# A change to a kernel

A Trainium2 kernel in raw Bass. Each change is traced through the code before it is run; then its result is given, and at the end why.

## The inputs

From the reference program:

~~~python
kernel_name = 'mk_seq_preln_d1_jaxref_r8_b1a0a3'
~~~

The reference program's inputs, by name, type and shape:

~~~text
L0_attn_x: float32 [2, 1024, 128]
L0_attn_W_kv: float32 [128, 32]
L0_attn_g_kv: float32 [32]
L0_attn_W_kdec: float32 [32, 128]
L0_attn_W_vdec: float32 [32, 128]
L0_attn_W_q: float32 [128, 64]
L0_attn_W_qdec: float32 [64, 128]
L0_attn_W_krope: float32 [128, 512]
L0_attn_W_qrope: float32 [64, 512]
L0_attn_W_o: float32 [128, 128]
L0_ffn_router_w: float32 [8, 128]
L0_ffn_gate_w: float32 [8, 352, 128]
L0_ffn_up_w: float32 [8, 352, 128]
L0_ffn_down_w: float32 [8, 128, 352]
~~~

## The kernel

This version passes the check below. Parts that the changes do not touch are left out, as marked.

~~~python
from contextlib import ExitStack
import numpy as np
import concourse.bass as bass
from concourse import mybir
F32 = mybir.dt.float32
F32R = mybir.dt.float32r
I32 = mybir.dt.int32
ALU = mybir.AluOpType
ACT = mybir.ActivationFunctionType
X = mybir.AxisListType.X
P = 128
B, T, D = 2, 1024, 128
NT = B * T // P
TB = T // P
H, DH, R = 16, 8, 32
RKV, RQ = 32, 64
HG = 4
G = H // HG
UNITS = B * G
CH = 512
NC = T // CH
KT = CH // P
VW = DH + 1
QK = 3 * (R + DH)
SCALE = float(1.0 / np.sqrt(np.float32(DH + R)))
NEG = -3.0e38
DIAG = [CH - P * d for d in range(KT)]
PCOLS = [c * KT * CH + sum(DIAG) for c in range(NC)]
def p_off(c, kt):
    return kt * CH if kt < c * KT else c * KT * CH + sum(DIAG[:kt - c * KT])
WORK = [KT, 2 * KT]
def before(c, j):
    return c * HG * WORK[0] + j * WORK[c]
PER_UNIT = HG * sum(WORK)
ITEMS = NC * HG
SLOTS = PER_UNIT // ITEMS
LEAD = 2 * SLOTS + 1
SCORES = [[(0,), (1,), (), (2,), (3,), ()], [(0, 1), (2,), (3,), (4, 5), (6,), (7,)]]
def chunk_of(n):
    for m in range(ITEMS):
        c, j = m // HG, m % HG
        if n < before(c, j) + WORK[c]:
            return m, n - before(c, j)
def plan(s, k):
    n = LEAD + SLOTS * s + k
    nxt, n = n >= PER_UNIT, n % PER_UNIT
    last = n - 2 if n >= 2 else n - 2 + PER_UNIT
    m, i = chunk_of(last)
    turned = m if i == WORK[m // HG] - 1 else None
    return nxt, n, turned, nxt and n >= 2
PRODUCTS = {(q // 2, 3 * (q % 2)): q for q in range(8)}
QUADS = sum(WORK)
E, I = 8, 352
IT = [P, P, I - 2 * P]
GU = 2 * I
TN = (2 * T - E) // P + E
ROW = D + 2
STEPS = 32
SBUF, SBUF_END = 16512, 229344
FREE = 6
XCUT = 16
YSPLIT = 5
FILL = [0, 8, 16, TN]
LOADS = [[(0, 2), (2, 6), (6, 11), (11, 16), (16, TN)], [(0, 2), (2, 6), (6, 14), (14, TN)]]
SLOT_TAB = P + TB * E + E + E * E + TB + TN * (E - 1) + TB * E + 2 * TB
def block_kernel(nc, x, w_qkv, w_kdec, w_vdec, w_qdec, g_kv, w_kr, w_qr, cosT, sinT, w_o, router, gate_up, down,
                 slot_tab, empty, out):
    con = nc.dram_tensor("content", (6, DH * H, B * T), F32, kind="Internal").ap()
    attn = nc.dram_tensor("attn", (P, NT, H * DH), F32, kind="Internal").ap()
    y1_d = nc.dram_tensor("mid", (P, TB, D), F32, kind="Internal").ap()
    xs_d = [nc.dram_tensor(f"slot_x{b}", (TN * P, ROW), F32, kind="Internal").ap() for b in range(B)]
    yc_d = [nc.dram_tensor(f"slot_y{b}", (2 * T + TN * P, D), F32, kind="Internal").ap() for b in range(B)]
    with ExitStack() as ctx:
        def sb(name, shape, dt=F32):
            return ctx.enter_context(nc.sbuf_tensor(name, shape, dt))
        def sem(name):
            return ctx.enter_context(nc.semaphore(name))
        home, top = {}, [SBUF]
        def sb(name, shape, dt=F32, at=None):
            size = 4 * int(np.prod(shape[1:]))
            if at is None:
                at = top[0]
                top[0] += (size + 31) // 32 * 32
            home[name] = at, at + size
            assert at + size <= SBUF_END, (name, at + size)
            return nc.alloc_sbuf_tensor_at(name, shape, dt, offset=at)
        def inside(what, *where):
            assert home[where[0]][0] <= home[what][0] and home[what][1] <= home[where[-1]][1], (what, where, home[what])
# ... lines 89 to 92 left out
        mask = sb("mask", [P, CH])
        ident = sb("ident", [P, P])
        gkv = sb("gkv", [P, 1])
        stack = [sb(f"stack{p}", [P, 2, HG, T], F32R) for p in range(2)]
        qs, ks = [s[:, 0, :, :] for s in stack], [s[:, 1, :, :] for s in stack]
# ... lines 98 to 107 left out
        m4 = sb("m4", [P, HG, KT])
        mrow = sb("mrow", [KT, 2, P], F32R)
# ... lines 110 to 132 left out
        at = home["qcT"][0]
# ... lines 134 to 147 left out
        at = home["xs_b"][1] + 31 & ~31
# ... lines 149 to 163 left out
        yc = [sb(f"yc_{b}", [P, 2 * TB, D], at=home["y1_0"][1] + 8 * T * b) for b in range(B)]
        inside("yc_1", "probs1")
        attT, x2T = [r1[:, :], attT1[:, :]], [r1[:, :], x2T1[:, :]]
        x1 = [xe0[:, :, 0:D], y1_c[:, :, :]]
        rest = [0]
        def part(n):
            rest[0] += n
            return tab[:, rest[0] - n:rest[0]]
        tri, base = part(P), part(TB * E + E)
        lower = part(E * E).rearrange("p (e f) -> p e f", f=E)
        full = part(TB)
        tile_n = part(TN * (E - 1)).rearrange("p (n e) -> p n e", e=E - 1)
        rev = part(TB * E).rearrange("p (t e) -> p t e", e=E)
        token = part(2 * TB).rearrange("p (k t o) -> p k t o", k=2, o=1)
        bank = [ctx.enter_context(nc.psum_tensor(f"bank{i}", [P, CH], F32)) for i in range(8)]
        MX, ST = bank[0:2], bank[2:5]
        PV, MT, WK = bank[5], bank[6], bank[7]
        GB, UB, XB, YB, HB = bank[0:2], bank[2:4], bank[4], bank[5], bank[6]
        ld_x = [sem(f"ld_x{i}") for i in range(4)]
        ld_w = sem("ld_w")
        ld_tab = sem("ld_tab")
        consts = sem("consts")
        gscaled = sem("gscaled")
        bnd = sem("bnd")
        mvd = sem("mvd")
        rsd = sem("rsd")
        rrd = sem("rrd")
        rbd = sem("rbd")
        xnd = sem("xnd")
        tpd = sem("tpd")
        xnTd = sem("xnTd")
        qkvd = sem("qkvd")
# ... lines 196 to 207 left out
        conh = sem("conh")
        conl = sem("conl")
        vpd = sem("vpd")
        vsd = sem("vsd")
# ... lines 212 to 226 left out
        mx_read = sem("mx_read")
        mt_done = sem("mt_done")
        mrow_ok = sem("mrow_ok")
        st_done = sem("st_done")
        exp_done = sem("exp_done")
# ... lines 232 to 285 left out
        at = NT * D
        wqkv, wkd, wvd, wqd, ones = [flat[:, at + P * i:at + P * i + n]
                                     for i, n in enumerate((RQ + RKV, H * DH, H * DH, H * DH, RKV))]
        wqd = wqd[0:RQ, :]
        at += 5 * P
# ... lines 291 to 295 left out
        xn = flat[:, 0:4 * CH].rearrange("p (t c) -> p t c", c=D)
        kvc = flat[:, 4 * CH:8 * CH]
        kvq = flat[:, 8 * CH:12 * CH]
        krb = flat[:, 12 * CH:13 * CH]
        kvn = flat[:, 16 * CH:20 * CH]
        con_h = [[flat[:, (20 + 2 * a + i) * CH:(21 + 2 * a + i) * CH] for i in range(2)] for a in range(2)]
        con_l = [[flat[:, (2 * a + i) * CH:(2 * a + i + 1) * CH] for i in range(2)] for a in range(2)]
        con_bank = [[bank[4 + i] for i in range(4)], [bank[i] for i in range(4)]]
        val_bank = [bank[4], bank[5], bank[0], bank[1]]
        def wait(eng, s, v):
            if v > 0:
                eng.wait_ge(s, v)
        def xs_tile(n):
            b, n = divmod(n, TN)
            return xs_c[:, n, :] if b else xs_a[:, n, :] if n < XCUT else xs_b[:, n - XCUT, :]
        def pv_before(u):
            return QUADS * u - 2 * KT if u > 0 else 0
        @block.sync
        def _(sp):
            for i in range(4):
                sp.dma_start(xs[:, 4 * i:4 * i + 4, :], x[:, 4 * i:4 * i + 4, :]).then_inc(ld_x[i], 16)
            sp.dma_start(wqkv[:, :], w_qkv).then_inc(ld_w, 16)
            sp.dma_start(wkd[RQ:RQ + RKV, :], w_kdec).then_inc(ld_w, 16)
            sp.dma_start(wvd[RQ:RQ + RKV, :], w_vdec).then_inc(ld_w, 16)
            sp.dma_start(wqd[:, :], w_qdec).then_inc(ld_w, 16)
            sp.dma_start(gkv[RQ:RQ + RKV, :], g_kv).then_inc(ld_w, 16)
            sp.dma_start(cos[:, :], cosT).then_inc(ld_tab, 16)
            sp.dma_start(sin[:, :], sinT).then_inc(ld_tab, 16)
            def load_rot(v):
                g = v % G
                sp.dma_start(wkr[:, :, :], w_kr[:, :, g * P:g * P + P]).then_inc(ld_wr, 16)
                sp.dma_start(wqr[:, :, :], w_qr[:, :, g * P:g * P + P]).then_inc(ld_wr, 16)
            load_rot(0)
            def load_latents(i):
                sp.wait_ge(qcl_ok, i + 1)
                c = slice(CH * i, CH * i + CH)
                sp.dma_start(qcT[RQ:2 * RQ, c].bitcast(F32), qcl[:, c]).then_inc(ld_qc[i // NC], 16)
            load_latents(0)
            load_latents(1)
            def store_content(i):
                for a in range(2):
                    sp.wait_ge(conl, 2 * i + a + 1)
                    high_rows = (con[0:3:2], con[3:5])[a][:, :, CH * i:CH * i + CH].rearrange("k p t -> p k t")
                    sp.dma_start(high_rows, con_h[a][i % 2].rearrange("p (o t) -> p o t", o=1)
                                 .to_broadcast([P, 2, CH])).then_inc(con_st[a], 16)
                    sp.dma_start(con[(1, 5)[a], :, CH * i:CH * i + CH], con_l[a][i % 2]).then_inc(con_st[a], 16)
            def load_content(v):
                p, b, g = v % 2, v // G, v % G
                wait(sp, st_done, PER_UNIT * (v - 1))
                for a in range(2):
                    sp.wait_ge(con_st[a], 64 * (b + 1))
                    if v < 2:
                        sp.wait_ge(ks_ones, v + 1)
                    src = con[3 * a:3 * a + 3, :, T * b:T * b + T].rearrange("k (d h) t -> (k d) h t", h=H)
                    sp.dma_start((ks, qs)[a][p][3 * R:QK, :, :].bitcast(F32),
                                 src[:, g * HG:g * HG + HG, :]).then_inc(ld_con[p], 16)
            def load_rotary(v, j, a):
                p = v % 2
                if j == 0:
                    sp.wait_ge(l_ready, 4 * v + 2 * a + 2)
                for k, lo in enumerate(([0, 1, 0], [0, 0, 1])[a]):
                    sp.dma_start((ks, qs)[a][p][R * k:R * k + R, j, :].bitcast(F32),
                                 rot[a][lo][R * j:R * j + R, :].bitcast(F32)).then_inc(ld_stk[p][j], 16)
            def store_att(v, c):
                b, g = v // G, v % G
                sp.wait_ge(att_ok, 2 * v + c + 1)
                sp.dma_start(attn[:, TB * b + KT * c:TB * b + KT * c + KT, g * (HG * DH):(g + 1) * (HG * DH)],
                             att[:, c, :, :]).then_inc(att_st[c], 16)
# ... lines 364 to 377 left out
            def load_slots(b, i):
                lo, hi = LOADS[b][i]
                dst = xs_c[:, lo:hi, :] if b else xs_a[:, lo:hi, :] if hi <= XCUT else xs_b[:, lo - XCUT:hi - XCUT, :]
                sp.dma_start(dst, xs_d[b][P * lo:P * hi, :].rearrange("(n p) h -> p n h", p=P))\
                  .then_inc(ld_xs[b][i], 16)
            for u in range(UNITS):
                last = u == UNITS - 1
                for s in range(ITEMS):
# ... lines 386 to 390 left out
                    for h in range(2):
                        n = 2 * s + h - 5
                        if 0 <= n < 2 * HG and not last:
                            wait(sp, st_done, PER_UNIT * u + before(s // HG, s % HG) + h * WORK[s // HG] // 2)
                            load_rotary(u + 1, n % HG, n // HG)
                    if s in (5, 7) and u > 0:
# ... lines 397 to 420 left out
                    if (u, s) == (UNITS - 1, 0):
                        sp.wait_ge(st_done, PER_UNIT * u)
                        for e in range(E):
                            sp.dma_start(gu_in[:, GU * e:GU * e + GU], gate_up[:, GU * e:GU * e + GU])\
# ... lines 425 to 462 left out
        def _(pool):
            pool.memset(ident[:, :], 0.0).then_inc(consts, 1)
            pool.memset(mask[:, :], 0.0).then_inc(consts, 1)
            pool.wait_ge(consts, 2)
# ... lines 467 to 475 left out
            for p in range(2):
                if p:
                    pool.wait_ge(ks_ones, p)
                pool.memset(ks[p][96:P, :, :].bitcast(F32), 1.0).then_inc(ks_ones, 1)
            pool.wait_ge(ks_ones, 2)
            def rotary_sum(v, i):
                pool.wait_ge(wk_free, 8 * v + 2 * i + 2)
                pool.tensor_tensor(out=t1[:, i % 3, :], in0=t1[:, i % 3, :], in1=t2[:, :],
                                   op=ALU.add).then_inc(s_ready, 1)
            def rotary_low(v, i):
                a, c = i // 2, i % 2
                pool.wait_ge(h_ready, 4 * v + i + 1)
                pool.tensor_tensor(out=rot[a][1][:, CH * c:CH * c + CH], in0=t1[:, i % 3, :],
                                   in1=rot[a][0][:, CH * c:CH * c + CH].bitcast(F32),
                                   op=ALU.subtract).then_inc(l_ready, 1)
            def low_weights(v):
                pool.wait_ge(wqh_ok, v + 1)
                pool.tensor_tensor(out=wql[:, :, :], in0=wqr[0:RQ, :, :], in1=wqh[0:RQ, :, :].bitcast(F32),
                                   op=ALU.subtract).then_inc(wql_ok, 1)
            def low_latents(i):
                c = slice(CH * i, CH * i + CH)
                pool.wait_ge(qch_ok, i + 1)
                pool.wait_ge(qcd, i + 1)
                pool.tensor_tensor(out=qcl[:, c].bitcast(F32R), in0=qcf[:, c], in1=qcT[0:RQ, c].bitcast(F32),
                                   op=ALU.subtract).then_inc(qcl_ok, 1)
# ... lines 501 to 509 left out
            def number(k):
                col = xe0[:, :, D:D + 1].bitcast(I32)
                if k == 0:
                    pool.wait_ge(ld_tab2, 16)
                    pool.wait_ge(pv_done, QUADS * G)
                else:
                    pool.wait_ge(scattered, 16 * TB)
                pool.tensor_copy(col, token[:, k, :, :]).then_inc(token_ok, 1)
                pool.wait_ge(route, 12)
                pool.tensor_copy(xe0[:, :, D + 1:ROW], w12[:, 0, k, :].rearrange("p (t o) -> p t o", o=1)).then_inc(token_ok, 1)
            def to_slots(b, k, t):
                pool.wait_ge(route, STEPS * b + 28)
                if b == 0:
                    pool.wait_ge(filled, 16 * 6)
                    pool.wait_ge(token_ok, 2 * k + 2)
                else:
                    pool.wait_ge(xe_ok, 4)
                n = TB * k + t
                pool.indirect_dma_start(
                    out=xs_d[b][:, :], out_offset=bass.IndirectOffsetOnAxis(ap=slot_i[:, b, n:n + 1], axis=0),
                    in_=xe1[:, k, t, :] if b else xe0[:, t, :], in_offset=None).then_inc(scattered, 16)
            def to_tokens(n):
                b = n // TN
                pool.wait_ge(y_ok, n + 1)
                pool.indirect_dma_start(
                    out=yc_d[b][:, :],
                    out_offset=bass.IndirectOffsetOnAxis(ap=xs_tile(n)[:, D:D + 1].bitcast(I32), axis=0),
                    in_=ys[:, n, :], in_offset=None).then_inc(spread[b], 16)
            for u in range(UNITS):
                last = u == UNITS - 1
                for s in range(ITEMS):
# ... lines 541 to 543 left out
                    for d in range(-1, KT):
# ... lines 545 to 551 left out
                        kt = c * KT + d
                        pool.wait_ge(exp_done, PER_UNIT * u + before(c, j) + kt + 1)
                        tri_p = probs[c][:, j, p_off(c, kt):p_off(c, kt) + P]
                        pool.affine_select(out=tri_p, in_=tri_p, compare_op=ALU.is_ge, fill=0.0, base=0,
# ... lines 556 to 573 left out
        def _(act):
# ... lines 575 to 579 left out
            for i in range(4):
                act.wait_ge(tpd, i + 1)
                act.activation(xnT[:, CH * i:CH * i + CH], bank[i][:, :], ACT.Copy).then_inc(xnTd, 1)
            def high_weights(v):
                act.wait_ge(ld_wr, 32 * (v + 1))
                act.activation(wqh[:, :, :], wqr[:, :, :], ACT.Copy).then_inc(wqh_ok, 1)
            high_weights(0)
            for i in range(4):
                act.wait_ge(qkvd, i + 1)
                act.activation(kvc[RQ:RQ + RKV, CH * i:CH * i + CH], bank[4 + i][RQ:RQ + RKV, :],
                               ACT.Copy).then_inc(kvcd, 1)
                act.activation(kvq[RQ:RQ + RKV, CH * i:CH * i + CH], bank[4 + i][RQ:RQ + RKV, :],
                               ACT.Square).then_inc(kvcd, 1)
                act.activation(qcT[0:RQ, CH * i:CH * i + CH], bank[4 + i][0:RQ, :], ACT.Copy).then_inc(qch_ok, 1)
                act.activation(qcf[:, CH * i:CH * i + CH], bank[4 + i][0:RQ, :], ACT.Copy).then_inc(qcd, 1)
            act.wait_ge(msd, 1)
            act.activation(krs[:, :], bank[4][:, 0:NT], ACT.Sqrt, bias=eps[:, 1:2]).then_inc(kr_in, 1)
            def high(v, i):
                a, c = i // 2, i % 2
                act.wait_ge(s_ready, 4 * v + i + 1)
                if v > 0:
                    for j in range(HG):
                        act.wait_ge(ld_stk[(v - 1) % 2][j], 96 * ((v + 1) // 2))
                act.activation(rot[a][0][:, CH * c:CH * c + CH], t1[:, i % 3, :], ACT.Copy).then_inc(h_ready, 1)
            def content_high(i):
                for a in range(2):
                    act.wait_ge(cond, 2 * i + a + 1)
                    if i == 2:
                        act.wait_ge(con_st[a], 64)
                    act.activation(con_h[a][i % 2].bitcast(F32R), con_bank[a][i][:, :], ACT.Copy).then_inc(conh, 1)
            high(0, 0)
            high(0, 1)
            content_high(0)
            high(0, 2)
            content_high(1)
            high(0, 3)
            for i in range(4):
                act.wait_ge(vpd, i + 1)
                act.activation(vals[:, KT * i:KT * i + KT, :, 0:DH],
                               val_bank[i][:, :].rearrange("p (t h d) -> p t h d", t=KT, h=H),
                               ACT.Copy).then_inc(vsd, 4)
            content_high(2)
            content_high(3)
            high_weights(1)
            def max_copy(v, m):
                act.wait_ge(mt_done, 8 * v + m + 1)
                wait(act, ld_m[(m - 2) % HG], 32 * v + 16 * (m // HG) + (16 if m % HG >= 2 else 0))
                act.activation(mrow[:, m % 2, :], MT[0:KT, 0:P], ACT.Copy, scale=-1.0).then_inc(mrow_ok, 1)
            def max_row(v, m):
                c, j = m // HG, m % HG
                act.wait_ge(mrow_ok, 8 * v + m + 1)
                act.dma_start(qs[v % 2][QK:QK + 1, j, CH * c:CH * c + CH].bitcast(F32),
                              mrow[:, j % 2, :].bitcast(F32)).then_inc(ld_m[j], 16)
            def weigh(u, c, j, kt):
                k = PER_UNIT * u + before(c, j) + kt
                d = kt - c * KT
                width = CH if d < 0 else DIAG[d]
                at = P if d == KT - 1 else 0
                act.wait_ge(st_done, k + 1)
                if u > 0:
                    act.wait_ge(pv_done, (pv_before(u) - KT if c == 0 else pv_before(u)) + kt + 1)
                act.activation(probs[c][:, j, p_off(c, kt):p_off(c, kt) + width],
                               ST[(before(c, j) + kt) % len(ST)][:, at:at + width], ACT.Exp,
                               scale=SCALE).then_inc(exp_done, 1)
            def pv_copy(v, c):
                act.wait_ge(pv_done, QUADS * v + (QUADS if c else KT))
                wait(act, sums_done, 2 * v + c - 1)
                act.activation(oT[:, c, :], PV[:, :], ACT.Copy).then_inc(pv_read, 1)
            def turned_att(i):
                act.wait_ge(at_turned, i + 1)
                c = i % NC
                act.activation(attT[i // NC][:, CH * c:CH * c + CH], WK[:, :], ACT.Copy).then_inc(attT_ok, 1)
            def turned_x(i):
                act.wait_ge(x_turned, i + 1)
                c = i % NC
                act.activation(x2T[i // NC][:, CH * c:CH * c + CH], (UB[1] if i == 2 else WK)[:, :],
                               ACT.Copy).then_inc(x2T_ok, 1)
            def root(i):
                rows = slice(KT * (i % NC), KT * (i % NC) + KT)
                act.wait_ge(mv_ok, KT * i + KT)
                act.activation(rstd2[:, rows], mv2[:, rows, 1], ACT.Sqrt, bias=eps[:, 0:1]).then_inc(sq_ok, 1)
            def exps(b):
                act.wait_ge(route, STEPS * b + 2)
                act.activation(pr[:, :, :], lg[:, :, :], ACT.Exp).then_inc(exp_ok, 1)
            def expert_high(e):
                c = slice(GU * e, GU * e + GU)
                act.wait_ge(ld_gu[e], 16)
                if e == 0:
                    for j in range(HG):
                        act.wait_ge(ld_stk[1][j], 96 * (UNITS // 2))
                    act.wait_ge(l_ready, 4 * UNITS)
                act.activation(gu_h[:, c], gu_in[:, c], ACT.Copy).then_inc(guh_ok, 1)
            for m in range((LEAD - 2) // KT):
                max_copy(0, m)
                max_row(0, m)
            for b in range(B):
                act.wait_ge(ld_qc[b], 16 * NC)
            for u in range(UNITS):
                last = u == UNITS - 1
                for s in range(ITEMS):
                    c, j = s // HG, s % HG
                    if s == HG and u == 0:
                        for a in range(2):
                            act.wait_ge(con_st[a], 128)
                    if s == HG and u > 0:
                        pv_copy(u - 1, 1)
                    for k in range(SLOTS):
                        for kt in SCORES[c][k]:
                            weigh(u, c, j, kt)
                        for ago in (2, 1):
                            at, k0 = divmod(SLOTS * s + k - ago, SLOTS)
                            if at < 0 and u == 0:
                                continue
                            _, _, m, nxt = plan(at, k0)
                            if m is not None and not (nxt and last):
                                if ago == 2:
                                    max_row(u + 1 if nxt else u, m)
                                else:
                                    max_copy(u + 1 if nxt else u, m)
                        if (s, k) == (6, 2) and u < UNITS - 2:
                            high_weights(u + 2)
                        i = {(1, 3): 0, (2, 3): 1, (3, 3): 2, (4, 2): 3}.get((s, k))
                        if i is not None and not last:
                            high(u + 1, i)
                        if (u, s, k) == (G, 7, 3):
                            turned_att(0)
                        if (u, s, k) == (G + 1, 0, 0):
                            turned_att(1)
                        if (u, s, k) == (G + 1, 5, 4):
# ... lines 709 to 714 left out
                        if (u, s, k) == (FREE, 0, 4):
                            exps(0)
                        if last and k == 5:
                            expert_high(s)
                    if s == ITEMS - 1:
                        pv_copy(u, 0)
            turned_att(2)
            pv_copy(UNITS - 1, 1)
            root(2)
            def x_high(n):
                act.wait_ge(xt_done, n + 1)
                if n >= 2:
                    act.wait_ge(u_full, n - 1)
                act.activation(xh[:, n % 2, :], XB[:, 0:P], ACT.Copy).then_inc(xh_ok, 1)
            def silu(n):
                act.wait_ge(g_full, n + 1)
                if n >= 2:
                    act.wait_ge(hid_ok, n - 1)
                act.activation(sg[:, n % 2, :], GB[n % 2][:, 0:I], ACT.Silu).then_inc(silu_ok, 1)
            def turned(n):
                act.wait_ge(ht_done, n + 1)
                if n >= 2:
                    act.wait_ge(y_full, n - 1)
                act.activation(hT[:, n % 2, 0:2 * P], HB[:, 0:2 * P], ACT.Copy).then_inc(ht_ok, 1)
                act.activation(hT[0:IT[2], n % 2, 2 * P:3 * P], HB[0:IT[2], 2 * P:3 * P], ACT.Copy).then_inc(ht_ok, 1)
            x_high(0)
            turned_x(2)
# ... lines 742 to 756 left out
        def _(dve):
# ... lines 758 to 776 left out
            def rotate(v, q, src):
                i, k = q // 2, q % 2
                c = i % 2
                dst, tab_r = ((t1[:, i % 3, :], cos), (t2[:, :], sin))[k]
                dve.wait_ge(wk_full, 8 * v + q + 1)
                if k == 0:
                    wait(dve, l_ready, 4 * v + (0, -2, -1, 1)[i])
                else:
                    wait(dve, s_ready, 4 * v + i)
                dve.tensor_tensor(out=dst, in0=src[:, :], in1=tab_r[:, CH * c:CH * c + CH],
                                  op=ALU.mult).then_inc(wk_free, 1)
# ... lines 788 to 801 left out
            def content_low(i):
                for a in range(2):
                    dve.wait_ge(conh, 2 * i + a + 1)
                    dve.tensor_tensor(out=con_l[a][i % 2].bitcast(F32R), in0=con_bank[a][i][:, :],
                                      in1=con_h[a][i % 2], op=ALU.subtract).then_inc(conl, 1)
            for q in range(4, 8):
                rotate(0, q, bank[q % 4])
            for i in range(4):
                content_low(i)
            dve.wait_ge(vsd, NT)
            dve.memset(PV[:, :], 0.0).then_inc(ks_ones, 1)
            def row_max(u, m, k):
                c, j = m // HG, m % HG
                n = before(c, j) + k
                count = PER_UNIT * u + n
                t, whole = (k // 2, k % 2 == 0) if c else (k, False)
                width = P * (t + 1)
                dve.wait_ge(mx_done, count + 1)
                if k == 0:
                    wait(dve, mt_done, 8 * u + m - 3)
                if whole:
                    dve.tensor_reduce(m4[:, j, t:t + 1], MX[n % len(MX)][:, :], X, ALU.max).then_inc(mx_read, 1)
                    return
                if c:
                    dve.wait_ge(mx_read, count)
                at = MX[n % len(MX)][:, 0:width]
                dve.tensor_tensor_reduce(at, at, mask[:, CH - width:CH], 1.0, m4[:, j, t:t + 1] if c else NEG,
                                         ALU.add, ALU.max, m4[:, j, t:t + 1]).then_inc(mx_read, 1)
            def normalise(v, c):
                o = WK[:, :].rearrange("p (t j v) -> p t j v", t=KT, j=HG)
                n = 2 * v + c
                dve.wait_ge(sums_done, n + 1)
                wait(dve, att_ok, n)
                dve.reciprocal(rec[:, :, :], o[:, :, :, DH]).then_inc(rec_ok, 1)
                dve.wait_ge(rec_ok, n + 1)
                if v < UNITS - 1:
                    wait(dve, att_st[c], 16 * v)
                    dst = att[:, c, :, :]
                else:
# ... lines 841 to 844 left out
            def bc(v):
                return v.rearrange("p (t o) -> p t o", o=1).to_broadcast([P, TB, E])
            def bc_row(v, n):
                return v.rearrange("p (o e) -> p o e", o=1).to_broadcast([P, n, v.shape[1]])
# ... lines 849 to 863 left out
            def mix(b):
# ... lines 865 to 943 left out
                dve.wait_ge(o_turned, b + 1)
                dve.tensor_reduce(tot[0:TB * E, :], WK[0:TB * E, 0:P], X, ALU.add).then_inc(route, 1)
                yield
                dve.wait_ge(route, done + 18)
# ... lines 948 to 993 left out
            def beats(stage, n):
                for _ in range(n):
                    next(stage, None)
            def expert_low(e):
                c = slice(GU * e, GU * e + GU)
                dve.wait_ge(guh_ok, e + 1)
                dve.tensor_tensor(out=gu_l[:, c], in0=gu_in[:, c], in1=gu_h[:, c].bitcast(F32),
                                  op=ALU.subtract).then_inc(gul_ok, 1)
            for n in range(LEAD):
                m, k = chunk_of(n)
                row_max(0, m, k)
            first = mix(0)
            BEATS = {(G + 1, 4, 1): 1, (G + 1, 4, 2): 1, (G + 1, 4, 4): 1, (G + 1, 4, 5): 1, (G + 1, 5, 0): 1,
                     (G + 1, 5, 1): 1, (G + 1, 5, 5): 1, (G + 1, 6, 0): 1, (G + 1, 6, 2): 1, (G + 1, 6, 4): 2,
                     (G + 1, 7, 0): 1,
                     (G + 2, 0, 2): 2, (G + 2, 0, 5): 1, (G + 2, 1, 0): 2, (G + 2, 1, 1): 2, (G + 2, 1, 2): 2,
                     (G + 2, 1, 4): 2, (G + 2, 1, 5): 2, (G + 2, 2, 0): 1, (G + 2, 2, 1): 2, (G + 2, 2, 2): 1,
                     (G + 2, 2, 5): 2, (G + 2, 3, 5): 2, (G + 2, 4, 0): 2, (G + 2, 4, 1): 2, (G + 2, 4, 2): 2,
                     (G + 2, 4, 4): 2, (G + 2, 4, 5): 2, (G + 2, 5, 0): 1}
            for u in range(UNITS):
                last = u == UNITS - 1
                for s in range(ITEMS):
                    for k in range(SLOTS):
                        nxt, n, _, _ = plan(s, k)
                        if not (nxt and last):
                            m, i = chunk_of(n)
                            row_max(u + 1 if nxt else u, m, i)
                        q = PRODUCTS.get((s, k))
                        if q is not None and not last:
                            rotate(u + 1, q, WK)
                        if k == 3 and s in (4, 5) and u > 0:
                            normalise(u - 1, s - 4)
                        beats(first, BEATS.get((u, s, k), 0))
                        if last and k == 5 and s > 0:
                            expert_low(s - 1)
            expert_low(E - 1)
            second = mix(1)
            normalise(UNITS - 1, 0)
            beats(second, 6)
            normalise(UNITS - 1, 1)
            def x_low(n):
                dve.wait_ge(xh_ok, n + 1)
                if n >= 2:
                    dve.wait_ge(u_full, n - 1)
                dve.tensor_tensor(out=xl[:, n % 2, :], in0=XB[:, 0:P], in1=xh[:, n % 2, :].bitcast(F32),
                                  op=ALU.subtract).then_inc(xl_ok, 1)
            def hidden(n):
                dve.wait_ge(u_full, n + 1)
                dve.wait_ge(silu_ok, n + 1)
                if n >= 2:
                    dve.wait_ge(ht_done, n - 1)
                dve.tensor_tensor(out=hid[:, n % 2, :], in0=UB[n % 2][:, 0:I], in1=sg[:, n % 2, :],
                                  op=ALU.mult).then_inc(hid_ok, 1)
            def keep(n):
                dve.wait_ge(y_full, n + 1)
                dve.tensor_scalar(ys[:, n, :], YB[:, 0:D], xs_tile(n)[:, D + 1:ROW], None, ALU.mult).then_inc(y_ok, 1)
            def copy_rows():
                dve.wait_ge(xn2_ok, 2 * TB)
                dve.tensor_copy(xe1[:, 1, :, 0:D], xe1[:, 0, :, 0:D]).then_inc(xe_ok, 1)
                dve.wait_ge(route, STEPS + 12)
                dve.tensor_copy(xe1[:, :, :, D + 1:ROW], w12[:, 1, :, :].rearrange("p k (t o) -> p k t o", o=1))\
                   .then_inc(xe_ok, 1)
            def combine(b, c, k):
                y1 = (y1_a, y1_c)[b][:, KT * c:KT * c + KT, :]
                rows = yc[b][:, 2 * KT * c:2 * KT * c + 2 * KT, :].rearrange("p (t k) h -> p t k h", k=2)[:, :, k, :]
                if k == 0:
                    dve.wait_ge(ld_yc[NC * b + c], 16)
                    if (b, c) == (0, 0):
                        dve.wait_ge(ld_y1, 16)
                else:
                    dve.wait_ge(sum_ok, NC * b + c + 1)
                dve.tensor_tensor(out=y1, in0=rows, in1=y1, op=ALU.add).then_inc((sum_ok, out_ok)[k], 1)
# ... lines 1066 to 1069 left out
            MORE = {1: 2, 2: 8, 3: 7, 4: 2, 5: 9, 6: 4}
# ... lines 1071 to 1090 left out
        def _(pe):
# ... lines 1092 to 1098 left out
            for i in range(4):
                pe.wait_ge(xnTd, i + 1)
                pe.matmul(bank[4 + i][0:RQ + RKV, :], wqkv[:, :], xnT[:, CH * i:CH * i + CH],
                          start=True, stop=True).then_inc(qkvd, 1)
            def project(v, q, dst):
                i, k = q // 2, q % 2
                a, c = i // 2, i % 2
                t = slice(T * (v // G) + CH * c, T * (v // G) + CH * c + CH)
                if a == 0:
                    mm = pe.matmul(dst[:, :], wkr[:, k, :], xnT[:, t], start=True, stop=True)
                else:
                    pe.matmul(dst[:, :], wqh[:, k, :], qcT[:, t], start=True, stop=False)
                    mm = pe.matmul(dst[:, :], wql[:, k, :], qcT[0:RQ, t], start=False, stop=True)
                mm.then_inc(wk_full, 1)
# ... lines 1113 to 1116 left out
            for i in range(4):
                pe.wait_ge(kvcd, 2 * i + 2)
                pe.wait_ge(qcd, i + 1)
                for t in range(4 * i, 4 * i + 4):
                    mm = pe.matmul(bank[4][:, t:t + 1], kvq[kv, P * t:P * t + P], ones[kv, 0:1],
                                   start=True, stop=True)
            mm.then_inc(msd, 1)
            pe.wait_ge(krd, 2)
            for i in range(4):
                for t in range(4 * i, 4 * i + 4):
                    mm = pe.matmul(bank[4 + i][kv, P * (t % 4):P * (t % 4) + P], krb[:, RKV * t:RKV * t + RKV],
                                   ident[:, :], start=True, stop=True)
                mm.then_inc(rbd, 1)
            pe.wait_ge(wql_ok, 1)
            pe.wait_ge(ld_qc[0], 16 * NC)
            for q in range(4, 8):
                pe.wait_ge(wk_free, q - 3)
                project(0, q, bank[q % 4])
            pe.wait_ge(gscaled, 2)
            def content(i):
                c = slice(CH * i, CH * i + CH)
                pe.wait_ge(kvnd, i + 1)
                pe.matmul(con_bank[0][i][:, :], wkd[kv, :], kvn[kv, c], start=True, stop=True).then_inc(cond, 1)
                pe.wait_ge(wk_free, 5 + i)
                pe.matmul(con_bank[1][i][:, :], wqd[:, :], qcf[:, c], start=True, stop=True).then_inc(cond, 1)
            content(0)
            content(1)
            for i in range(4):
                pe.wait_ge(conl, 2 * i + 1 if i < 2 else 2 * (i - 2) + 2)
                for t in range(4):
                    mm = pe.matmul(val_bank[i][:, P * t:P * t + P], kvn[kv, CH * i + P * t:CH * i + P * t + P],
                                   wvd[kv, :], start=True, stop=True)
                mm.then_inc(vpd, 1)
            content(2)
            content(3)
            def max_chunk(u, m, k):
                p, c, j = u % 2, m // HG, m % HG
                n = before(c, j) + k
                t, half = (k, 0) if c == 0 else (k // 2, k % 2)
                width = CH if c and half == 0 else max(P * (t + 1), 2 * P)
                if k == 0 and c == 0:
                    if j == 0:
                        pe.wait_ge(ld_con[p], 32 * (u // 2 + 1))
                    pe.wait_ge(ld_stk[p][j], 96 * (u // 2 + 1))
                wait(pe, mx_read, PER_UNIT * u + n + 1 - len(MX))
                q0 = CH * c + P * t
                k0 = CH * half
                pe.matmul(MX[n % len(MX)][:, 0:width], qs[p][0:QK, j, q0:q0 + P], ks[p][0:QK, j, k0:k0 + width],
                          start=True, stop=True).then_inc(mx_done, 1)
            def turn_max(u, m):
                c, j = m // HG, m % HG
                wait(pe, mx_read, PER_UNIT * u + before(c, j) + WORK[c])
                wait(pe, mrow_ok, 8 * u + m)
                pe.transpose(MT[0:KT, 0:P], m4[:, j, :], ident[:, :]).then_inc(mt_done, 1)
            def score(u, c, j, kt):
                p = u % 2
                n = before(c, j) + kt
                d = kt - c * KT
                width = CH if d < 0 else max(DIAG[d], 2 * P)
                if kt == 0:
                    pe.wait_ge(ld_m[j], 32 * u + 16 * (c + 1))
                wait(pe, exp_done, PER_UNIT * u + n + 1 - len(ST))
                q0 = CH * c + CH - width
                pe.matmul(ST[n % len(ST)][:, 0:width], ks[p][0:QK + 1, j, P * kt:P * kt + P],
                          qs[p][0:QK + 1, j, q0:q0 + width], start=True, stop=True).then_inc(st_done, 1)
            def quad(u, c, kt):
                b, g = u // G, u % G
                d = kt - c * KT
                width = CH if d < 0 else DIAG[d]
                if kt == 0:
                    wait(pe, pv_read, 2 * u + c)
                pe.wait_ge(exp_done, PER_UNIT * u + before(c, HG - 1) + kt + 1)
                if d >= 0:
                    pe.wait_ge(masked, 2 * HG * KT * u + HG * KT * c + KT * (HG - 1) + d + 1)
                for j in range(HG):
                    mm = pe.matmul(PV[32 * j:32 * j + VW, CH - width:CH], vals[:, TB * b + kt, HG * g + j, :],
                                   probs[c][:, j, p_off(c, kt):p_off(c, kt) + width],
                                   start=(kt == 0), stop=(kt == WORK[c] - 1))
                mm.then_inc(pv_done, 1)
            def turn_sums(v, c):
                pe.wait_ge(pv_read, 2 * v + c + 1)
                for t in range(KT):
                    tr = pe.transpose(WK[:, P * t:P * t + P], oT[:, c, P * t:P * t + P], ident[:, :])
                tr.then_inc(sums_done, 1)
            def turn_att(i):
                pe.wait_ge(ld_at[i], 16)
                pe.wait_ge(att_ok, NC * (i // NC + 1) * G - (1 if i == 2 else 0))
                for t in range(KT):
                    tr = pe.transpose(WK[:, P * t:P * t + P], at_n[:, KT * (i % NC) + t, :], ident[:, :])
                tr.then_inc(at_turned, 1)
            def attended(i):
                pe.wait_ge(attT_ok, i + 1)
                pe.wait_ge(ld_wo, 32)
                for t in range(KT):
                    q = CH * (i % NC) + P * t
                    mm = pe.matmul(WK[:, P * t:P * t + P], attT[i // NC][:, q:q + P], wo[:, :], start=True, stop=True)
                mm.then_inc(wo_done, 1)
            def turn_x(i):
                for t in range(KT):
                    m = KT * (i % NC) + t
                    pe.wait_ge(xn2_ok, KT * i + t + 1)
                    row = xe1[:, 0, m, 0:D] if i // NC else xe0[:, m, 0:D]
                    tr = pe.transpose((UB[1] if i == 2 else WK)[:, P * t:P * t + P], row, ident[:, :])
                tr.then_inc(x_turned, 1)
            def logits(b):
                pe.wait_ge(x2T_ok, NC * b + NC)
                for t in range(TB):
                    mm = pe.matmul(WK[:, E * t:E * t + E], x2T[b][:, P * t:P * t + P], rw[:, :], start=True, stop=True)
                mm.then_inc(logit_ok, 1)
            both = oo.rearrange("p t e -> p (t e)")
            def turn_choice(b):
                pe.wait_ge(route, STEPS * b + 17)
                pe.transpose(WK[0:TB * E, 0:P], both, ident[:, :]).then_inc(o_turned, 1)
            def rank(b):
                pe.wait_ge(ld_tab2, 16)
                pe.wait_ge(route, STEPS * b + 19)
                pe.matmul(WK[:, 0:TB * E + E], totb[0:TB * E, :], base[0:TB * E, :], start=True, stop=False)\
                  .then_inc(ranks_ok, 1)
                pe.matmul(WK[:, 0:TB * E], tri, both, start=False, stop=True).then_inc(ranks_ok, 1)
            pe.wait_ge(vsd, NT)
            pe.wait_ge(ks_ones, 1)
            for n in range(LEAD):
                m, k = chunk_of(n)
                max_chunk(0, m, k)
                if n >= KT + 1 and (n - 1) % KT == 0:
                    if n == KT + 1:
                        pe.wait_ge(conl, 5)
                    turn_max(0, n // KT - 1)
            pe.wait_ge(conl, 8)
            pe.wait_ge(ks_ones, 3)
            pe.wait_ge(ld_qc[1], 16 * NC)
            for u in range(UNITS):
                last = u == UNITS - 1
                for s in range(ITEMS):
                    c, j = s // HG, s % HG
                    for k in range(SLOTS):
                        for kt in SCORES[c][k]:
                            score(u, c, j, kt)
                        nxt, n, m, turn_nxt = plan(s, k)
                        if not (nxt and last):
                            i, kk = chunk_of(n)
                            max_chunk(u + 1 if nxt else u, i, kk)
                        if m is not None and not (turn_nxt and last):
                            turn_max(u + 1 if turn_nxt else u, m)
                        q = PRODUCTS.get((s, k))
                        if q is not None and not last:
                            if q == 0:
                                pe.wait_ge(ld_wr, 32 * (u + 2))
                                wait(pe, att_ok, 2 * (u - 1))
                                if u == G + 1:
                                    pe.wait_ge(attT_ok, 2)
                                if u == FREE:
                                    pe.wait_ge(x2T_ok, 2)
                            if q == 4:
# ... lines 1271 to 1275 left out
                            pe.wait_ge(wk_free, 8 * (u + 1) + q)
                            project(u + 1, q, WK)
                        if (u, s, k) == (G, 7, 2):
                            turn_att(0)
# ... lines 1280 to 1303 left out
                        if k == 2 and s in (4, 5) and u > 0:
                            pe.wait_ge(wk_free, 8 * min(u + 2, UNITS))
                            wait(pe, att_ok, 2 * (u - 1) + s - 4)
                            if u == G + 1:
                                pe.wait_ge(y1_ok, s - 3)
# ... lines 1309 to 1332 left out
            pe.wait_ge(ld_dw, 16)
            pe.wait_ge(mx_read, PER_UNIT * UNITS)
            pe.wait_ge(exp_done, PER_UNIT * UNITS)
            pe.wait_ge(mrow_ok, 8 * UNITS)
            def turn_in(n):
                b, m = divmod(n, TN)
                for i, (lo, hi) in enumerate(LOADS[b]):
                    if lo == m:
                        pe.wait_ge(ld_xs[b][i], 16)
                if n >= 1:
                    pe.wait_ge(xl_ok, n)
                pe.transpose(XB[:, 0:P], xs_tile(n)[:, 0:D], ident[:, :]).then_inc(xt_done, 1)
            def expand(n, e):
                i = n % 2
# ... lines 1347 to 1354 left out
                pe.wait_ge(xl_ok, n + 1)
                pe.matmul(GB[i][:, 0:I], xl[:, i, :], gu_h[:, g], start=False, stop=True).then_inc(g_full, 1)
                pe.matmul(UB[i][:, 0:I], xl[:, i, :], gu_h[:, up], start=False, stop=True).then_inc(u_full, 1)
            def turn_hidden(n):
                pe.wait_ge(hid_ok, n + 1)
                if n >= 1:
                    pe.wait_ge(ht_ok, 2 * n)
                for i in range(3):
                    tr = pe.transpose(HB[0:IT[i], P * i:P * i + P], hid[:, n % 2, P * i:P * i + IT[i]], ident[:, :])
                tr.then_inc(ht_done, 1)
            def contract(n, e):
                pe.wait_ge(ht_ok, 2 * n + 2)
                if n >= 1:
                    pe.wait_ge(y_ok, n)
                for i in range(3):
                    mm = pe.matmul(YB[:, 0:D], hT[0:IT[i], n % 2, P * i:P * i + P],
                                   dw[0:IT[i], bass.ds(e * (3 * D) + D * i, D)], start=(i == 0), stop=(i == 2))
                mm.then_inc(y_full, 1)
            def expert(n):
                b, m = divmod(n, TN)
                if m == 0:
                    pe.wait_ge(route, STEPS * b + STEPS)
                return pe.value_load(tile_i[0:1, b, m:m + 1], min_val=0, max_val=E - 1)
# ... lines 1378 to 1405 left out
def slots_tables():
# ... lines 1407 to 1412 left out
    row = np.concatenate([
# ... lines 1414 to 1416 left out
        np.tile(E - np.arange(E, dtype=np.float32), TB)])
    token = 2 * TB * q[:, None] + np.concatenate([2 * np.arange(TB), 2 * np.arange(TB) + 1])[None, :]
    token = token.astype(np.float32)
    return np.concatenate([tri, base, count, np.tile(row, (P, 1)), token], 1)
def tables():
    inv_freq = 1.0 / 10000.0 ** (np.arange(0, R, 2, dtype=np.float32) / R)
    freqs = np.outer(np.arange(T, dtype=np.float32), inv_freq)
    emb = np.concatenate([freqs, freqs], -1).T
    sign = np.where(np.arange(R) < R // 2, -1.0, 1.0).astype(np.float32)[:, None]
    return np.tile(np.cos(emb), (HG, 1)), np.tile(np.sin(emb) * sign, (HG, 1))
def by_feature(w):
    return w.reshape(-1, H, DH).transpose(0, 2, 1).reshape(w.shape)
def partners(w):
    halves = w.reshape(w.shape[0], H, 2, R // 2)
    return np.stack([w, halves[:, :, ::-1].reshape(w.shape)], 1)
def kernel(**inputs):
# ... lines 1433 to 1435 left out
    at, ff = "L0_attn_", "L0_ffn_"
# ... lines 1437 to 1455 left out
    args = [nc.dram_tensor(k, v.shape, mybir.dt.from_np(v.dtype), kind="ExternalInput").ap() for k, v in ins.items()]
    out = nc.dram_tensor("out", (P, NT, D), F32, kind="ExternalOutput").ap()
# ... lines 1458 to 1461 left out
~~~

## The check

Each version is built for the chip and then run in the instruction-level simulator with its race detector on. The run must end, and the outputs must be finite and agree with the reference within bounds. A version can fail by a data race, a semaphore race, a deadlock, NaN or inf, wrong values, a read of memory that it has not written, or a refusal by the build. The simulator fills memory that was never written with NaN and refuses most reads of bytes that still belong to an earlier tile. The race detector takes semaphore waits and drains, with what follows from them, as order. Queue order serves between TensorE's matmuls and transposes, except in the row-tile case below; on another engine it does not order a compute instruction's write after an earlier compute instruction's read, whatever the distance. It also counts as data races, when nothing orders them, two engines on one PSUM bank and 32-partition quadrant, reads included; two matmuls from different row tiles of one tiling mode into one bank and quadrant; and two Pool instructions in which different Q7 cores both read or both write the same 16 partitions, the cores being counted from each operand's start partition. A wait on an engine's compute instruction covers its earlier compute instructions. Most reads of SBUF or PSUM bytes last written under another tensor's name are refused, padding included.

## Change 1, to the kernel above

~~~diff
--- before.py
+++ after.py
@@ -34,7 +34,7 @@
 PER_UNIT = HG * sum(WORK)
 ITEMS = NC * HG
 SLOTS = PER_UNIT // ITEMS
-LEAD = 2 * SLOTS + 1
+LEAD = 2 * SLOTS + 2
 SCORES = [[(0,), (1,), (), (2,), (3,), ()], [(0, 1), (2,), (3,), (4, 5), (6,), (7,)]]
 def chunk_of(n):
     for m in range(ITEMS):
@@ -43,11 +43,14 @@
             return m, n - before(c, j)
 def plan(s, k):
     n = LEAD + SLOTS * s + k
-    nxt, n = n >= PER_UNIT, n % PER_UNIT
-    last = n - 2 if n >= 2 else n - 2 + PER_UNIT
-    m, i = chunk_of(last)
-    turned = m if i == WORK[m // HG] - 1 else None
-    return nxt, n, turned, nxt and n >= 2
+    return n >= PER_UNIT, n % PER_UNIT
+TURNS = {(6, 3): (0, True), (7, 3): (1, True), (7, 5): (2, True), (0, 3): (3, False), (2, 1): (4, False),
+         (3, 1): (5, False), (4, 3): (6, False), (5, 5): (7, False)}
+def turn_bank(m):
+    s, k = next(at for at, (i, _) in TURNS.items() if i == m)
+    c, j = s // HG, s % HG
+    return before(c, j) + SCORES[c][k][-1]
+TURN_AT = [turn_bank(m) for m in range(ITEMS)]
 PRODUCTS = {(q // 2, 3 * (q % 2)): q for q in range(8)}
 QUADS = sum(WORK)
 E, I = 8, 352
@@ -176,8 +179,8 @@
         rev = part(TB * E).rearrange("p (t e) -> p t e", e=E)
         token = part(2 * TB).rearrange("p (k t o) -> p k t o", k=2, o=1)
         bank = [ctx.enter_context(nc.psum_tensor(f"bank{i}", [P, CH], F32)) for i in range(8)]
-        MX, ST = bank[0:2], bank[2:5]
-        PV, MT, WK = bank[5], bank[6], bank[7]
+        MX, ST = [bank[0], bank[1], bank[6]], bank[2:5]
+        PV, WK = bank[5], bank[7]
         GB, UB, XB, YB, HB = bank[0:2], bank[2:4], bank[4], bank[5], bank[6]
         ld_x = [sem(f"ld_x{i}") for i in range(4)]
         ld_w = sem("ld_w")
@@ -308,6 +311,9 @@
         def xs_tile(n):
             b, n = divmod(n, TN)
             return xs_c[:, n, :] if b else xs_a[:, n, :] if n < XCUT else xs_b[:, n - XCUT, :]
+        def turned_max(u, m):
+            n = len(ST) - 1 if u == 0 and m < 3 else TURN_AT[m]
+            return ST[n % len(ST)][0:KT, CH - P:CH]
         def pv_before(u):
             return QUADS * u - 2 * KT if u > 0 else 0
         @block.sync
@@ -624,7 +630,7 @@
             def max_copy(v, m):
                 act.wait_ge(mt_done, 8 * v + m + 1)
                 wait(act, ld_m[(m - 2) % HG], 32 * v + 16 * (m // HG) + (16 if m % HG >= 2 else 0))
-                act.activation(mrow[:, m % 2, :], MT[0:KT, 0:P], ACT.Copy, scale=-1.0).then_inc(mrow_ok, 1)
+                act.activation(mrow[:, m % 2, :], turned_max(v, m), ACT.Copy, scale=-1.0).then_inc(mrow_ok, 1)
             def max_row(v, m):
                 c, j = m // HG, m % HG
                 act.wait_ge(mrow_ok, 8 * v + m + 1)
@@ -669,7 +675,7 @@
                         act.wait_ge(ld_stk[1][j], 96 * (UNITS // 2))
                     act.wait_ge(l_ready, 4 * UNITS)
                 act.activation(gu_h[:, c], gu_in[:, c], ACT.Copy).then_inc(guh_ok, 1)
-            for m in range((LEAD - 2) // KT):
+            for m in range(3):
                 max_copy(0, m)
                 max_row(0, m)
             for b in range(B):
@@ -690,7 +696,9 @@
                             at, k0 = divmod(SLOTS * s + k - ago, SLOTS)
                             if at < 0 and u == 0:
                                 continue
-                            _, _, m, nxt = plan(at, k0)
+                            m, nxt = TURNS.get((at % ITEMS, k0), (None, False))
+                            if at < 0:
+                                nxt = False
                             if m is not None and not (nxt and last):
                                 if ago == 2:
                                     max_row(u + 1 if nxt else u, m)
@@ -1014,7 +1022,7 @@
                 last = u == UNITS - 1
                 for s in range(ITEMS):
                     for k in range(SLOTS):
-                        nxt, n, _, _ = plan(s, k)
+                        nxt, n = plan(s, k)
                         if not (nxt and last):
                             m, i = chunk_of(n)
                             row_max(u + 1 if nxt else u, m, i)
@@ -1166,8 +1174,7 @@
             def turn_max(u, m):
                 c, j = m // HG, m % HG
                 wait(pe, mx_read, PER_UNIT * u + before(c, j) + WORK[c])
-                wait(pe, mrow_ok, 8 * u + m)
-                pe.transpose(MT[0:KT, 0:P], m4[:, j, :], ident[:, :]).then_inc(mt_done, 1)
+                pe.transpose(turned_max(u, m), m4[:, j, :], ident[:, :]).then_inc(mt_done, 1)
             def score(u, c, j, kt):
                 p = u % 2
                 n = before(c, j) + kt
@@ -1176,6 +1183,10 @@
                 if kt == 0:
                     pe.wait_ge(ld_m[j], 32 * u + 16 * (c + 1))
                 wait(pe, exp_done, PER_UNIT * u + n + 1 - len(ST))
+                m = {at: m for m, at in enumerate(TURN_AT)}.get((n - len(ST)) % PER_UNIT)
+                owner = u + 1 if m in (0, 1, 2) and n >= len(ST) else u
+                if m is not None and owner < UNITS:
+                    pe.wait_ge(mrow_ok, 8 * owner + m + 1)
                 q0 = CH * c + CH - width
                 pe.matmul(ST[n % len(ST)][:, 0:width], ks[p][0:QK + 1, j, P * kt:P * kt + P],
                           qs[p][0:QK + 1, j, q0:q0 + width], start=True, stop=True).then_inc(st_done, 1)
@@ -1237,10 +1248,11 @@
             pe.wait_ge(ks_ones, 1)
             for n in range(LEAD):
                 m, k = chunk_of(n)
+                if n == 2:
+                    pe.wait_ge(conl, 5)
                 max_chunk(0, m, k)
                 if n >= KT + 1 and (n - 1) % KT == 0:
-                    if n == KT + 1:
-                        pe.wait_ge(conl, 5)
+                    wait(pe, mrow_ok, n // KT - 1)
                     turn_max(0, n // KT - 1)
             pe.wait_ge(conl, 8)
             pe.wait_ge(ks_ones, 3)
@@ -1252,7 +1264,8 @@
                     for k in range(SLOTS):
                         for kt in SCORES[c][k]:
                             score(u, c, j, kt)
-                        nxt, n, m, turn_nxt = plan(s, k)
+                        nxt, n = plan(s, k)
+                        m, turn_nxt = TURNS.get((s, k), (None, False))
                         if not (nxt and last):
                             i, kk = chunk_of(n)
                             max_chunk(u + 1 if nxt else u, i, kk)
~~~

### Trace

1. The hunks in diff order:
- `LEAD` goes from 13 to 14. `plan` shrinks to `(nxt, n)`.
- `TURNS` fixes the slot of each row-max transpose. `TURN_AT` gives the score number whose bank it uses.
- `MX` grows to banks 0, 1, 6. `MT` (bank 6) disappears.
- `turned_max(u, m)` places the transposed maxima in `ST[...][0:KT, 384:512]`, so banks 2, 3 or 4.
- On ACT, `max_copy` reads that place, the prologue has `range(3)`, and the loop takes m from `TURNS`.
- DVE unpacks the shorter `plan`.
- On PE, `turn_max` loses `wait(pe, mrow_ok, 8 * u + m)` and writes `turned_max`. `score` gains a `mrow_ok` wait.
- In the PE prologue, `conl` 5 is awaited at n == 2 and `mrow_ok` before each turn. The main loop uses `TURNS`.

2. Constants: PER_UNIT = 48, SLOTS = 6, `before(0,j)` = 4j, `before(1,j)` = 16+8j. `TURN_AT`:
- m0 (6,3): 32+5 = 37, ST[1]
- m1 (7,3): 45, ST[0]
- m2 (7,5): 47, ST[2]
- m3 (0,3): 2, ST[2]
- m4 (2,1): 9, ST[0]
- m5 (3,1): 13, ST[1]
- m6 (4,3): 21, ST[0]
- m7 (5,5): 31, ST[1]

3. Are the maxima complete at each turn? With n = 14+6s+k, chunk 3 of the next unit is issued at (6,1), chunk 7 at (6,5), chunk 11 at (7,3), chunk 15 at (0,1), 23 at (1,3), 31 at (2,5), 39 at (4,1), and 47 at (5,3). Each precedes its turn, and `wait(pe, mx_read, PER_UNIT * u + before(c, j) + WORK[c])` needs nothing issued later on PE. The prologue turns at n = 5, 9, 13 give m = 0, 1, 2, matching ACT's `range(3)`.

4. Is bank 6 free as MX[2]? It was `con_bank[0][2]`, last read by `content_low(2)` with a = 0, which raises `conl` to 5. PE waits for 5 at n == 2, just before the first use. DVE reaches that increment before its row maxima, so no cycle arises. MX slots rotate by n % 3, 48 divides by 3, and `max_chunk` waits `mx_read` n+1-3, which is the right lag. Bank 4 in the prologue: the values in it are read by ACT before `vsd`, and PE has waited `vsd` NT.

5. Can the next score overwrite maxima not yet copied? Score 5 of unit 0 has (5-3) = 2, so m = 3, and it waits `mrow_ok` 4. Score 40 has 37, so m0 with owner u+1, and waits 8(u+1)+1. Score 0 has 45, so m1 with n < 3 and owner u, and waits 8u+2. Score 2 maps to m2 and waits 8u+3. In unit 0 the prologue copies raise `mrow_ok` to 3. For the last unit, owner 8 is skipped as no such turn exists. These waits close the copy-before-overwrite direction.

6. Does any of these waits cycle? `max_copy` m0 sits on ACT in slot (6,4), after weighs whose scores precede score 40 in (7,0). m2's copy is in ACT slot (0,0), behind weigh 0, which needs only score 0; score 2 is in (0,3). m3's copy is in (0,4), before score 5 in (1,1). `max_row` one slot later is well ahead of each kt == 0 score: m3 is needed at s = 3, m4 at s = 4. `max_copy` for m0 awaits `ld_m[2]` at 32v, which m6 of the previous unit supplies. The `mrow` pair is still protected, and no deadlock appears.

7. Do score and turn overlap in bytes? Score 2 (kt 2, d 2) writes width 256; scores 9, 13, 21, 37 and 45 write 384; scores 31 and 47 write 256. The turn uses columns 384:512, so bytes are disjoint. Clearing written-bits by the transpose harms nothing, since each score is a single `start=True, stop=True` matmul. The transpose is fp32 of [128, 4], giving [4, 128] in one bank, so the shape is legal.

8. Disjoint bytes do not settle the bank. Who else touches ST[2] around slot (0,3) of unit 0? PE issues:
 - `score(0, 0, 0, 2)`, writing ST[2][:, 0:256] and raising `st_done` to 3;
 - `max_chunk` for n = 17, waiting `mx_read` 15;
 - `turn_max(0, 3)`, waiting `mx_read` 16 and writing ST[2][0:4, 384:512].

 ACT in the same slot runs `weigh(0, 0, 0, 2)`. It does `act.wait_ge(st_done, k + 1)` with value 3, then reads `ST[2][:, 0:256]` over all 128 partitions, including quadrant 0. As the Trainium skill's PSUM page states, two engines in one bank and quadrant collide even at disjoint columns.

9. Does something order weigh 2 against the transpose? Transpose after exp would need `exp_done` ≥ 3 before it. Score 2's own wait is 2+1-3 = 0, and `turn_max` has only `mx_read`. DVE's increment for chunk 15 belongs to its slot (0,1), and `row_max` waits `mx_done`, `mx_read` or `mt_done`, never `exp_done`. No earlier DVE work can depend on exp 2 either, since PE's chunks up to 15 were issued before score 2. Exp after transpose would need a wait on `mt_done` 4, but weigh 2 stands before `max_copy(0, 3)` on ACT and waits only `st_done` 3. A wait on the score does not cover the later transpose.

10. Can unprinted PE lines intervene? The lines from the score loop through `turn_max` are contiguous, so no hidden wait fits between them. The pattern repeats: at (6,3), score 37 in ST[1] is read by weigh 37 while `turn_max` m0 waits `mx_read` 48(u+1)+4, again without `exp_done`. `max_copy` reads on the same engine as the weighs and adds no cross-engine reader.

11. Does removal of PE's old `mrow_ok` wait add another fault? It guarded the single MT area. Step 5's waits in `score`, plus the prologue's wait, replace it, so this part holds.

12. Forecast: synchronisation of the copied maxima is sound and values would probably be right, but ACT's exp read and PE's transpose share a bank and quadrant with no order between them. The first instance is unit 0, slot (0,3), bank 4. It should be reported as a data race, a PSUM bank conflict; no deadlock or build refusal was found ahead of it.

Verdict before the run: it fails with a data race (chance of passing: 6 in 100).

### Result

The version failed with a data race.

~~~text
PsumBankConflict: PSUM bank conflict (core 0): PE WRITE(bank4) and the earlier Activation READ(bank4) both use PSUM bank 4, partitions 0-31, and nothing orders them: the earlier instruction is Activation instruction #52 and engine PE is only synchronized with Activation instructions through #48.
Prior Instruction I-1748 : ACT Activation wait:S[st_done]>=3 out=[dt.float32@probs0_74_set+896:[[5120, 128], [1, 256]]] in=[dt.float32@bank4_set:[[512, 128], [1, 256]], 0, 0.15811388194561005, 0] func=ActivationFunctionType.Exp  update:S[exp_done]++1
Current Instruction I-6116 :  PE Matmult wait:S[mx_read]>=16 out=[dt.float32@bank4_set+384:[[512, 4], [1, 128]]] in=[dt.float32@ident_54_set:[[128, 128], [1, 128]], dt.float32@m4_71_set+12:[[16, 128], [1, 4]]] start_tensor_calc=True stop_tensor_calc=True is_transpose=True tile_size=(128, 32) tile_position=(0, 0)  update:S[mt_done]++1
~~~

## Trying a fix

Steps 8 and 9 found this: Activation instruction #52, `Exp` after `st_done` 3, reads bank 4, while PE's transpose, waiting only `mx_read` 16, writes it. `turn_max` must also await `exp_done` for score `TURN_AT[m]`; maxima 0 to 2 belong one unit later, curing step 10's repeats.

~~~diff
--- before.py
+++ after.py
@@ -1175,4 +1175,5 @@
                 c, j = m // HG, m % HG
                 wait(pe, mx_read, PER_UNIT * u + before(c, j) + WORK[c])
+                wait(pe, exp_done, PER_UNIT * (u - 1 if m < 3 else u) + TURN_AT[m] + 1)
                 pe.transpose(turned_max(u, m), m4[:, j, :], ident[:, :]).then_inc(mt_done, 1)
             def score(u, c, j, kt):
~~~

The wait asks 3 for the reported turn and 38 for unit 1's first, exactly the exp of the bank reused; prologue values are at most 0 and skipped. ACT reaches each such weigh before its `max_copy`, so the printed lines show no cycle. PE now stops on the score it has just issued, so work in left-out lines, such as a late quad that `pv_copy` needs, could still cause a deadlock. That seems unlikely. Chance of passing: 86 in 100.

The patched version passed the check.

The pass confirms that the `exp_done` wait orders each `turn_max` transpose of the main loop behind the `Exp` that reads its bank, and no deadlock appeared, including from the left-out quads that the forecast could only guess at. The patched version was not run on a chip. This cures the fault and keeps the placement in `ST`. It gives up the overlap of a transpose with the `Exp` of the score just issued.

## Why change 1 failed

The rule that decides the case is on the Trainium skill's PSUM page: two engines in one bank and quadrant need an order between them, even where their columns are disjoint. In the passing kernel, `MT` owned bank 6 and `wait(pe, mrow_ok, 8 * u + m)` covered its reader.

A chip could be harmed: the page measured TensorE writes against ScalarE reads raising `PSUM_COLLISION`, with wrong data for readers (this kernel: not run).

The trace in hindsight. Steps 8 and 9 decided it. The slots, the `TURN_AT` values, the widths and the semaphore counts recompute as written. One remark in step 6 is too narrow: m2's copy reaches slot (0, 0) only for u > 0, where `weigh` 0 needs more than score 0, since it also awaits `pv_done` 12u - 11. `pv_copy(u - 1, 0)` just before it on ACT has already awaited 12u - 8, so the finding there is unchanged. The failing run agrees with step 10 that no unprinted line orders the first pair, but it did not show the repeat at (6, 3) or the absence of a deadlock. The patched version kept the waits of step 5, added one more in `turn_max` and ran to the end, which supports steps 5 and 6. It orders the repeats as well, so no run shows one of them alone. The trace names no second fault, and none appeared.

To carry over. When a PSUM result loses its own bank and moves into unused columns of a bank that another engine still reads, look for an order, in either direction, between that read and the write, since disjoint columns do not prevent a conflict in one bank and quadrant.
